# A change to a kernel

A Trainium2 kernel in raw Bass. Each change is traced through the code before it is run; then its result is given, and at the end why.

## The inputs

From the reference program:

~~~python
kernel_name = 'mk_vit_tower_d4_tok_img512_r4_fbfe20'
~~~

The reference program's inputs, by name, type and shape:

~~~text
x: float32 [64, 3, 96, 96]
L0_tok_w: float32 [128, 768]
L0_tok_b: float32 [128]
L0_attn_w_qkv: float32 [384, 128]
L0_attn_w_proj: float32 [128, 128]
L0_attn_b_proj: float32 [128]
L0_attn_ln_gamma: float32 [128]
L0_attn_ln_beta: float32 [128]
L0_ffn_rw: float32 [7, 128]
L0_ffn_rb: float32 [7]
L0_ffn_w1: float32 [8, 128, 512]
L0_ffn_b1: float32 [8, 512]
L0_ffn_w2: float32 [8, 512, 128]
L0_ffn_b2: float32 [8, 128]
L1_attn_W_in: float32 [128, 772]
L1_attn_conv_w: float32 [512, 4]
L1_attn_conv_b: float32 [512]
L1_attn_dt_bias: float32 [4]
L1_attn_A_log: float32 [4]
L1_attn_D_skip: float32 [4]
L1_attn_gnorm_w: float32 [256]
L1_attn_W_out: float32 [256, 128]
L1_attn_n1_g: float32 [128]
L1_attn_n1_b: float32 [128]
L1_attn_ffn_w1: float32 [128, 512]
L1_attn_ffn_b1: float32 [512]
L1_attn_ffn_w2: float32 [512, 128]
L1_attn_ffn_b2: float32 [128]
L1_attn_n3_g: float32 [128]
L1_attn_n3_b: float32 [128]
L1_ffn_Wr: float32 [128, 8]
L1_ffn_br: float32 [8]
L1_ffn_W1: float32 [8, 128, 512]
L1_ffn_b1: float32 [8, 512]
L1_ffn_W2: float32 [8, 512, 128]
L1_ffn_b2: float32 [8, 128]
L2_attn_WQ: float32 [8, 128, 64]
L2_attn_WV: float32 [8, 128, 64]
L2_attn_WU: float32 [512, 128]
L2_ffn_Wg: float32 [128, 8]
L2_ffn_W1: float32 [8, 128, 256]
L2_ffn_b1: float32 [8, 256]
L2_ffn_W2: float32 [8, 256, 128]
L2_ffn_b2: float32 [8, 128]
L3_attn_wq: float32 [8, 64, 16]
L3_attn_wk: float32 [8, 64, 16]
L3_attn_wv: float32 [8, 64, 16]
L3_attn_wo: float32 [128, 512]
L3_attn_gamma: float32 [128]
L3_attn_beta: float32 [128]
L3_ffn_r_w1: float32 [128, 32]
L3_ffn_r_b1: float32 [32]
L3_ffn_r_w2: float32 [32, 3]
L3_ffn_r_b2: float32 [3]
L3_ffn_wq0: float32 [128, 128]
L3_ffn_wk0: float32 [128, 128]
L3_ffn_wv0: float32 [128, 128]
L3_ffn_wo0: float32 [128, 128]
L3_ffn_wq1: float32 [128, 128]
L3_ffn_wk1: float32 [128, 64]
L3_ffn_wv1: float32 [128, 64]
L3_ffn_wo1: float32 [128, 128]
L3_ffn_wq2: float32 [128, 128]
L3_ffn_wk2: float32 [128, 16]
L3_ffn_wv2: float32 [128, 16]
L3_ffn_wo2: float32 [128, 128]
~~~

## The kernel

This version passes the check below. Parts that the changes do not touch are left out, as marked.

~~~python
from contextlib import ExitStack, contextmanager
import numpy as np
import concourse.bass as bass
from concourse import mybir
F32 = mybir.dt.float32
BF16 = mybir.dt.bfloat16
F32R = mybir.dt.float32r
ALU = mybir.AluOpType
ACT = mybir.ActivationFunctionType
AX = mybir.AxisListType.X
BATCH = 64
S = 36
D = 128
# ... lines 14 to 16 left out
P = TB * S
G = -(-BATCH // TB)
NH = 8
HD = 16
SLOT = 32
QUAD = 4
CHUNKS = [(c, min(QUAD, G - c)) for c in range(0, G, QUAD)]
NT = BATCH * S // 128
# ... lines 25 to 27 left out
def steps(eng, step, depth, count=G):
# ... lines 29 to 36 left out
def live(t, k, count=G):
    return not isinstance(t, int) or 0 <= t - k < count
def at_least(eng, sem, value):
    if not isinstance(value, int) or value > 0:
        eng.wait_ge(sem, value)
class Shared:
    pass
def keep_busy(pe, m, psum, n):
    for _ in range(n):
        pe.matmul(psum[:, 0:256], m.ident, m.const[:, 0:256], start=True, stop=True, skip_group_check=True)
class Weights:
    def __init__(self, wv, scale, wqk=None, wo=None, own=None, factors=None):
        self.wqk, self.wv, self.wo, self.scale, self.own, self.factors = wqk, wv, wo, scale, own, factors
        self.fold = factors is not None
@contextmanager
def semaphores(nc, prefix, again=None):
    made = []
    with ExitStack() as ctx:
        def sem(name):
            made.append((again or ctx).enter_context(nc.semaphore(f"{prefix}_{name}")))
            return made[-1]
        yield sem
        if again is None:
            with nc.Block() as block:
                @block.gpsimd
                def _(pool):
                    for s in made:
                        pool.sem_clear(s)
def patch_phase(nc, m, io):
    with ExitStack() as ctx:
        sem = ctx.enter_context(semaphores(nc, "tok"))
        loaded = [sem(f"loaded{c}") for c in range(len(CHUNKS))]
# ... lines 69 to 78 left out
        block = ctx.enter_context(nc.Block())
        @block.sync
        def _(sp):
            sp.dma_start(m.const[:, :], io["const"]).then_inc(w_loaded, 16)
            sp.dma_start(tokw[:, :], io["tokw"]).then_inc(w_loaded, 16)
            for n, (c, k) in enumerate(CHUNKS[0::2]):
                sp.dma_start(pats[:, :, c * P:(c + k) * P], io["patches"][:, :, c * P:(c + k) * P]).then_inc(loaded[2 * n], 16)
# ... lines 86 to 96 left out
            def turn(n):
                c, k = CHUNKS[n]
                pe.wait_ge(biased, n + 1)
                at_least(pe, h_ready, n - 1)
                for g in range(k):
                    mm = pe.transpose(m.bank[2 + n % 2][0:P, g * D:(g + 1) * D],
                                      hT[:, n % 2, g * P:(g + 1) * P], m.ident[:, :])
                mm.then_inc(turned, 1)
# ... lines 105 to 125 left out
        def _(dve):
            for n, (c, k) in enumerate(CHUNKS):
                dve.wait_ge(turned, n + 1)
                dve.tensor_copy(m.H[:, c * D:(c + k) * D], m.bank[2 + n % 2][0:P, 0:k * D]).then_inc(h_ready, 1)
            dve.wait_ge(h_ready, len(CHUNKS))
# ... lines 131 to 139 left out
    depth = 7 if post_norm else 6
    marked = spare and not post_norm
    with ExitStack() as ctx:
        sem = ctx.enter_context(semaphores(nc, name))
        sb = lambda s, shape, dt=F32: ctx.enter_context(nc.sbuf_tensor(f"{name}_{s}", shape, dt))
        w_loaded = sem("w_loaded")
        stat_chain = sem("stat_chain")
        var_eps = sem("var_eps")
        rstd_ready = sem("rstd_ready")
        xn_ready = sem("xn_ready")
        xt_psum = sem("xt_psum")
        xt_ready = sem("xt_ready")
# ... lines 152 to 165 left out
        y_psum = sem("y_psum")
# ... lines 167 to 172 left out
        bn6 = sb("bn6", [P, 2, 6])
        mv = sb("mv", [P, 2, 2])
        ve = sb("ve", [P, 2, 1])
        rstd = sb("rstd", [P, 2, 1])
# ... lines 177 to 181 left out
        shift = sb("shift", [P, 2, NH])
# ... lines 183 to 207 left out
            h_done = sem("h_done")
# ... lines 209 to 218 left out
        block = ctx.enter_context(nc.Block())
        @block.sync
        def _(sp):
            if not w.fold:
                sp.dma_start(wqk[:, :, :], w.wqk).then_inc(w_loaded, 16)
                sp.dma_start(wo[:, :, :], w.wo).then_inc(w_loaded, 16)
            else:
                sp.dma_start(wqk[:, 0, 0:256], w.own).then_inc(w_loaded, 16)
                sp.dma_start(f_in[:, :], w.factors).then_inc(w_loaded, 16)
            if w.wv is not None:
                sp.dma_start(wv[:, :, :], w.wv).then_inc(w_loaded, 16)
            if early is not None:
                early(sp)
# ... lines 232 to 521 left out
def group_statistics(dve, src, bn6, mv, done):
    for c, k in CHUNKS:
        for g in range(c, c + k):
            dve.bn_stats(bn6[:, g, :], src[:, g * D:(g + 1) * D])
        dve.drain()
        for g in range(c, c + k):
            ins = dve.bn_aggr(mv[:, g, :], bn6[:, g, :])
        ins.then_inc(done, 1)
def inverse_deviations(pool, m, mv, rstd, stats_ready, var_eps, rstd_ready):
    for n, (c, k) in enumerate(CHUNKS):
        pool.wait_ge(stats_ready, n + 1)
        r = rstd[:, c:c + k]
        pool.tensor_tensor(r, mv[:, c:c + k, 1:2].rearrange("p g c -> p (g c)"), m.eps[0:P, :].broadcast_to([P, k]), ALU.add).then_inc(var_eps, 1)
        pool.wait_ge(var_eps, n + 1)
        pool.tensor_tensor(r, r, m.mhalf[0:P, :].broadcast_to([P, k]), ALU.pow).then_inc(rstd_ready, 1)
def prepare_phase(nc, m, name, router=None, bias=None, means=False, tiled=False, rows=None, raw_rows=None):
    width, count = (128, NT) if tiled else (P, G)
    with ExitStack() as ctx:
        sem = ctx.enter_context(semaphores(nc, name, m.kept))
# ... lines 541 to 547 stand in the diff
        xt_ready = sem("xt_ready")
        lg_psum = sem("lg_psum")
        done = sem("done")
# ... lines 551 to 557 stand in the diff
        def _(sp):
            if router is not None:
                sp.dma_start(wr[:, :], router).then_inc(w_loaded, 16)
            if raw_rows is not None:
                for c, k in CHUNKS:
                    sp.dma_start(raw_rows[c * P:(c + k) * P, :].rearrange("(g p) d -> p g d", p=P),
                                 m.H[:, c * D:(c + k) * D].rearrange("p (g d) -> p g d", d=D)).then_inc(rows_stored, 16)
            if rows is not None:
                for n, (c, k) in enumerate(CHUNKS):
                    sp.wait_ge(xn_ready, n + 1)
                    sp.dma_start(rows[c * P:(c + k) * P, :].rearrange("(g p) d -> p g d", p=P),
# ... lines 569 to 575 stand in the diff
                pe.wait_ge(w_loaded, 16)
            def route(n):
                c, k = CHUNKS[n]
                pe.wait_ge(xt_ready, n + 1)
# ... lines 580 to 586 stand in the diff
                    mm = pe.transpose(m.bank[n % 2][:, g * P:(g + 1) * P], m.XN[:, (c + g) * D:(c + g + 1) * D], m.ident[0:P, 0:P])
                mm.then_inc(xt_psum, 1)
                if router is not None and n:
                    route(n - 1)
            if router is not None:
# ... lines 592 to 610 stand in the diff
                    dve.tensor_reduce(m.MEANS[:, c * TB:(c + k) * TB], m.XT[:, c * P:(c + k) * P].rearrange("p (b s) -> p b s", s=S),
                                      AX, ALU.add).then_inc(done, 1)
                dve.wait_ge(done, len(CHUNKS))
            if router is not None:
                dve.wait_ge(lg_psum, 1)
                dve.tensor_tensor(m.LG[0:width, 0:count * 8].rearrange("p (g e) -> p g e", e=8),
                                  m.bank[2][0:width, 0:count * 8].rearrange("p (g e) -> p g e", e=8),
                                  bias.unsqueeze(1).broadcast_to([width, count, 8]), ALU.add).then_inc(done, 1)
                dve.wait_ge(done, 1)
# ... lines 620 to 634 left out
def tree_gates(m, sem, sb):
    own, sig = sem("gate_chain"), sem("gate_sigmoid")
# ... lines 637 to 641 left out
    def last(dve):
# ... lines 643 to 646 left out
        for i in range(2):
            up = (left, right)[i][:, :, 0:1]
# ... lines 649 to 653 left out
def best_gates(m, sem, sb, best):
    own, own2, exped, shifted = sem("gate_start"), sem("gate_chain"), sem("gate_exped"), sem("gate_shifted")
    top, tot = sb("top", [128, NT]), sb("tot", [128, NT])
    pr, one, two, tmp = (sb(s, [128, NT, 8]) for s in ("pr", "one", "two", "tmp"))
    shape = [128, NT, 8]
    gate = m.GATE[:, :].rearrange("p (g e) -> p g e", e=8)
    wide = lambda x: x[:, :].unsqueeze(2).broadcast_to(shape)
# ... lines 661 to 686 left out
PARTS = [(0, 0), (0, 1), (1, 0)]
def experts_phase(nc, m, name, w1, w2, b1, func, experts, chunks, b2=None, dst=None, gates=None):
    W, count, blocks = (P, G, CHUNKS) if b2 is None else (128, NT, BLOCKS)
    nb = len(blocks)
    before = 0 if b2 is None else 1
    every = before + experts * nb
    with ExitStack() as ctx:
        sem = ctx.enter_context(semaphores(nc, name))
        sb = lambda s, shape, dt=F32: ctx.enter_context(nc.sbuf_tensor(f"{name}_{s}", shape, dt))
        w1_loaded = [sem("w1_loaded0"), sem("w1_loaded1")]
        loaded = [sem("loaded0"), sem("loaded1")]
        b_loaded = sem("b_loaded")
        hid_psum = sem("hid_psum")
        hid_ready = sem("hid_ready")
        w_high = sem("w_high")
        w_split = sem("w_split")
        x_split = sem("x_split")
        y_psum = sem("y_psum")
        y_used = sem("y_used")
        w1s = sb("w1s", [128, 2, chunks * 128])
        w2s = sb("w2s", [128, 2, chunks * 128])
        b1s = sb("b1s", [128, 2, chunks])
        w1p = sb("w1p", [128, 2, 2, chunks * 128], F32R)
        xp = sb("xp", [128, 2, count * W], F32R)
        hid = sb("hid", [128, 2, chunks, QUAD * W])
# ... lines 712 to 719 left out
            h_done = sem("h_done")
# ... lines 721 to 724 left out
        block = ctx.enter_context(nc.Block())
# ... lines 726 to 759 left out
                def up(n):
                    c0, k = blocks[n]
                    for c in range(chunks):
                        i = n * chunks + c
                        if i >= 4:
                            pe.wait_ge(hid_ready, e * (nb * chunks) + (i - 3))
                        for a, b in PARTS:
                            mm = pe.matmul(m.quad_bank[:, i % 4, 0:k * W], w1p[:, u, a, c * 128:(c + 1) * 128],
                                           xp[:, b, c0 * W:(c0 + k) * W], start=((a, b) == PARTS[0]), stop=((a, b) == PARTS[-1]))
                        mm.then_inc(hid_psum, 1)
                def down(n):
                    c0, k = blocks[n]
                    pe.wait_ge(hid_ready, e * (nb * chunks) + (n + 1) * chunks)
                    if n == 0:
                        at_least(pe, y_used, e * nb + before)
                    elif n > 1:
                        pe.wait_ge(y_used, e * nb + (n - 1 + before))
                    for g in range(k):
                        for c in range(chunks):
                            mm = pe.matmul(m.bank[n % 2][0:W, g * D:(g + 1) * D], hid[:, n % 2, c, g * W:(g + 1) * W],
                                           w2s[:, u, c * 128:(c + 1) * 128], start=(c == 0), stop=(c == chunks - 1))
                    mm.then_inc(y_psum, 1)
# ... lines 782 to 894 left out
ES = 8
ROUTE = {}
for _name, _width in (("before", P), ("ones", 8 * G), ("full", NT), ("tile", 43), ("slot", 128), ("high", 2 * G), ("low", 2 * G), ("real", 1)):
# ... lines 898 to 900 left out
def sorted_experts_phase(nc, m, name, io, func, chunks, best, stored, x_rows, y_rows):
    hid_n = chunks * 128
# ... lines 903 to 906 left out
    with ExitStack() as ctx:
        sem = ctx.enter_context(semaphores(nc, name))
        sb = lambda s, shape, dt=F32: ctx.enter_context(nc.sbuf_tensor(f"{name}_{s}", shape, dt))
# ... lines 910 to 913 left out
        kept = lambda n: m.kept.enter_context(nc.semaphore(f"{name}_{n}"))
        gathered = [kept(f"gathered{b}") for b in range(XB)]
        scattered = [kept(f"scattered{b}") for b in range(YB)]
        xt_psum, xt_ready = sem("xt_psum"), sem("xt_ready")
        staged, hid_psum, hid_ready = sem("staged"), sem("hid_psum"), sem("hid_ready")
        y_psum, y_done = sem("y_psum"), sem("y_done")
        loaded = [sem(f"loaded{n}") for n in range(len(CHUNKS))]
        h_done = sem("h_done")
        rt = sb("rt", [128, ROUTE_WIDTH])
        const = lambda n, p=P: rt[0:p, ROUTE[n][0]:ROUTE[n][0] + ROUTE[n][1]]
# ... lines 924 to 930 left out
        one = [sb(f"one{k}", [P, ES, G]) for k in range(best)]
        both = sb("both", [P, ES, G]) if best == 2 else one[0]
# ... lines 933 to 945 left out
        src = sb("src", [128, tiles], mybir.dt.uint32)
        dst = sb("dst", [128, tiles], mybir.dt.uint32)
# ... lines 948 to 951 left out
        hid = sb("hid", [128, 2, hid_n])
        ys = sb("ys", [128, YB, D])
        y = sb("y", [P, best, G * D])
        block = ctx.enter_context(nc.Block())
        em = lambda x: x[:, :, :].rearrange("p e g -> p g e")
        shape = [P, G, ES]
        wide = lambda x: x.unsqueeze(2).broadcast_to(shape)
# ... lines 959 to 1010 left out
            def turn(j):
                pe.wait_ge(gathered[j % XB], 16 * (j // XB + 1))
                at_least(pe, xt_ready, j - 1)
                pe.transpose(m.bank[2 + j % 2][:, 0:128], xs[:, j % XB, :], m.ident[:, :]).then_inc(xt_psum, 1)
            def up(j):
                pe.wait_ge(xt_ready, j + 1)
                pe.wait_ge(staged, j + 1)
                for h in range(halves):
                    at_least(pe, hid_ready, j * halves + h - 3)
                    for c in range(2):
                        n = (2 * h + c) * 128
                        mm = pe.matmul(m.quad_bank[:, (j * halves + h) % 4, c * 128:(c + 1) * 128], w1t[:, j % 3, n:n + 128],
                                       xT[:, j % 2, :], start=True, stop=True)
                    mm.then_inc(hid_psum, 1)
            def down(j):
                pe.wait_ge(hid_ready, (j + 1) * halves)
                at_least(pe, y_done, j - 1)
                for c in range(chunks):
                    mm = pe.matmul(m.bank[j % 2][:, 0:D], hid[:, j % 2, c * 128:(c + 1) * 128], w2t[:, j % 3, c * 128:(c + 1) * 128],
                                   start=(c == 0), stop=(c == chunks - 1))
                mm.then_inc(y_psum, 1)
# ... lines 1032 to 1054 left out
        def _(dve):
# ... lines 1056 to 1158 left out
            for n, (c, k) in enumerate(CHUNKS):
                dve.wait_ge(loaded[n], 16 * best * (1 + (c + k == G)))
                for i in range(best):
                    if i:
                        dve.wait_ge(h_done, n * best + i)
                    for g in range(c, c + k):
                        rows = last if g == G - 1 else P
                        h = m.H[0:rows, g * D:(g + 1) * D]
                        ins = dve.scalar_tensor_tensor(out=h, in0=y[0:rows, i, g * D:(g + 1) * D], scalar=gate[0:rows, i, g:g + 1],
# ... lines 1168 to 1174 left out
def time_steps(nc, m):
    with ExitStack() as ctx:
        sb = lambda s, shape: ctx.enter_context(nc.sbuf_tensor(f"dt_{s}", shape, F32))
        sem = ctx.enter_context(semaphores(nc, "dt", m.kept))
        own = sem("chain")
# ... lines 1180 to 1183 left out
        block = ctx.enter_context(nc.Block())
        @block.scalar
        def _(act):
            act.activation(a[:, :], m.small("A_log"), ACT.Exp).then_inc(exped, 1)
            act.wait_ge(absolute, 1)
            act.activation(u[:, :], r[:, :], ACT.Exp, scale=-1.0).then_inc(exped, 1)
# ... lines 1190 to 1206 left out
def state_space_phase(nc, m, io):
    with ExitStack() as ctx:
        sem = ctx.enter_context(semaphores(nc, "ss"))
        sb = lambda s, shape, dt=F32: ctx.enter_context(nc.sbuf_tensor(f"ss_{s}", shape, dt))
# ... lines 1211 to 1228 left out
        y_psum = sem("y_psum")
# ... lines 1230 to 1239 left out
        stats = sem("stats")
        eps_added = sem("eps_added")
        rstd_ready = sem("rstd_ready")
        normed = sem("normed")
# ... lines 1244 to 1249 stand in the diff
        half = sb("half", [128, 20])
        wtap = sb("wtap", [128, TAPS, 512])
# ... lines 1252 to 1272 left out
        bn6 = sb("bn6", [P, 2, 6])
        mv = sb("mv", [P, 2, 2])
        ve = sb("ve", [P, 2, 1])
# ... lines 1276 to 1282 stand in the diff
            for dst, src in ((win, io["ss_win"]), (ch, io["ss_ch"]), (drow, io["ss_drow"])):
                sp.dma_start(dst[:, :], src).then_inc(w_loaded, 16)
            sp.dma_start(wout[:, :, :], io["ss_wout"]).then_inc(w_loaded, 16)
            sp.dma_start(wtap[:, :, :], io["ss_taps"]).then_inc(w_loaded, 16)
        @block.gpsimd
        def _(pool):
            def step(t, par):
                q = 1 - par
                if live(t, 1):
                    g = t - 1
                    at_least(pool, z_psum, g - 1)
                    pool.tensor_copy(xTs[:, q, :], m.XT[:, bass.ts(g, P)]).then_inc(xts_ready, 1)
                if live(t, 5):
                    g = t - 5
                    pool.wait_ge(normed, g + 1)
                    at_least(pool, t_psum, g - 1)
                    pool.tensor_tensor(tt[:, q, :], yt[:, q, :], m.row("n1_g"), ALU.mult).then_inc(scaled, 1)
                    pool.wait_ge(scaled, g * 3 + 1)
                    pool.tensor_tensor(tt[:, q, :], tt[:, q, :], m.row("n1_b"), ALU.add).then_inc(scaled, 1)
                    pool.wait_ge(scaled, g * 3 + 2)
                    pool.tensor_tensor(m.T[:, bass.ts(g, D)], tt[:, q, :], m.row("ffn_b2"), ALU.add).then_inc(scaled, 1)
# ... lines 1304 to 1328 left out
        def _(pe):
            pe.wait_ge(w_loaded, 80)
            pe.wait_ge(prepared, 4)
            def step(t, par):
# ... lines 1333 to 1354 left out
                if live(t, 3):
# ... lines 1356 to 1362 left out
                    mm.then_inc(y_psum, 1)
# ... lines 1364 to 1377 left out
                        mm = pe.matmul(o_bank[0:P, 0:D], yT[:, c * P:(c + 1) * P], wout[:, c, :], start=(c == 0), stop=(c == 1))
                    mm.then_inc(o_psum, 1)
# ... lines 1380 to 1387 stand in the diff
            act.wait_ge(prepared, 4)
            def step(t, par):
                q = 1 - par
                if live(t, 2):
# ... lines 1392 to 1399 left out
                    act.activation(xc[:, par, :], m.bank[3][0:P, 0:CW + P], ACT.Copy).then_inc(xc_ready, 1)
                    act.wait_ge(z_psum, g + 1)
                    at_least(act, yz_ready, g - 1)
                    act.activation(zs[:, par, :], m.bank[1][0:P, 0:CW], ACT.Tanh, scale=0.5).then_inc(z_tanh, 1)
                if live(t, 4):
# ... lines 1405 to 1407 left out
                    act.activation(yT[:, :], m.bank[0][:, 0:2 * P], ACT.Copy).then_inc(yt_ready, 1)
                if live(t, 0):
# ... lines 1410 to 1412 left out
                    for c in range(4):
                        x = m.bank[2][:, c * P:(c + 1) * P]
                        act.activation(cv[:, par, c, :], x, ACT.Identity, scale=0.5, bias=half[:, 16 + c:17 + c])
                        th_c = act.activation(th[:, par, c, :], x, ACT.Tanh, scale=0.5, bias=half[:, 16 + c:17 + c])
# ... lines 1417 to 1421 left out
                    at_least(act, ssq_ready, g)
                    act.activation(sq[:, :], yz[:, q, :], ACT.Square, accum_out=ssq[:, q, :]).then_inc(ssq_ready, 1)
# ... lines 1424 to 1430 stand in the diff
            dve.memset(xp[:, :, :, 0:TAPS - 1].rearrange("p a b k -> p (a b) k"), 0.0).then_inc(prepared, 1)
            dve.wait_ge(w_loaded, 80)
            dve.tensor_tensor(wtap[:, :, :], wtap[:, :, :], win[:, CW:CW + 512].unsqueeze(1).broadcast_to([128, TAPS, 512]),
# ... lines 1434 to 1437 left out
            dve.drain().then_inc(prepared, 1)
            dve.wait_ge(prepared, 4)
            def step(t, par):
                q = 1 - par
                if live(t, 0):
                    g = t
# ... lines 1444 to 1449 stand in the diff
                    at_least(dve, xc_psum, g - 1)
                    dve.scalar_tensor_tensor(out=sx[:, q, :, :].rearrange("p c j -> p (c j)"), in0=th[:, q, :, :].rearrange("p c j -> p (c j)"),
                                             scalar=1.0, in1=cv[:, q, :, :].rearrange("p c j -> p (c j)"), op0=ALU.add, op1=ALU.mult).then_inc(silu, 1)
                    at_least(dve, seg_psum, g - 1)
                    dve.tensor_tensor(cum[:, q, :, :], m.upto.unsqueeze(1).broadcast_to([P, NS, P]),
                                      m.DTA[:, bass.ds(g * 8, NS)].unsqueeze(2).broadcast_to([P, NS, P]), ALU.mult).then_inc(cum_ready, 1)
                if live(t, 2):
                    g = t - 2
                    dve.wait_ge(xc_ready, g + 1)
                    at_least(dve, mix_ready, g)
                    dve.tensor_tensor(cbm[:, :], xc[:, par, CW:CW + P], m.upto, ALU.mult).then_inc(masked, 1)
                    at_least(dve, y_psum, g - 1)
                    dve.tensor_tensor(xdt[:, par, :].rearrange("p (n c) -> p n c", n=NS), xc[:, par, 0:CW].rearrange("p (n c) -> p n c", n=NS),
                                      m.DT[:, bass.ds(g * 8, NS)].unsqueeze(2).broadcast_to([P, NS, 64]), ALU.mult).then_inc(xdt_ready, 1)
                    dve.wait_ge(decay, g + 1)
                    dve.wait_ge(masked, g + 1)
                    dve.tensor_tensor(M[:, par, :, :], L[:, :, :], cbm[:, :].unsqueeze(1).broadcast_to([P, NS, P]), ALU.mult).then_inc(mix_ready, 1)
# ... lines 1467 to 1469 left out
                if live(t, 5):
                    g = t - 5
                    dve.wait_ge(rstd_ready, g + 1)
                    dve.tensor_scalar(yt[:, q, :], yt[:, q, :], mv[:, q, 0:1], rstd[:, q, :], ALU.subtract, ALU.mult).then_inc(normed, 1)
                if live(t, 3):
                    g = t - 3
                    dve.wait_ge(y_psum, g + 1)
# ... lines 1477 to 1484 left out
                if live(t, 4):
# ... lines 1486 to 1488 left out
                    at_least(dve, normed, g - 1)
                    at_least(dve, scaled, (g - 2) * 3 + 1) if not isinstance(t, int) or g > 1 else None
                    dve.scalar_tensor_tensor(out=yt[:, par, :], in0=o_bank[0:P, 0:D], scalar=rms[:, par, :],
                                             in1=m.XN[:, bass.ts(g, D)], op0=ALU.mult, op1=ALU.add).then_inc(sum_ready, 1)
                    dve.wait_ge(sum_ready, g + 1)
                    at_least(dve, eps_added, g - 1)
                    dve.bn_stats(bn6[:, par, :], yt[:, par, :]).then_inc(stats, 1)
# ... lines 1496 to 1542 stand in the diff
    while real % parts:
        parts += 1
    part = real // parts
    with ExitStack() as ctx:
        sem = ctx.enter_context(semaphores(nc, "bn", m.kept))
        sb = lambda s, shape: ctx.enter_context(nc.sbuf_tensor(f"bn_{s}", shape, F32))
        own = sem("own")
        stats_ready = sem("stats_ready")
        pool_own = sem("pool_own")
        rstd_ready = sem("rstd_ready")
# ... lines 1553 to 1556 left out
        bn6, mv, ve, rstd = sb("bn6", [128, parts, 6]), sb("mv", [128, 2]), sb("ve", [128, 1]), sb("rstd", [128, 1])
        scale, shift = sb("scale", [128, 1]), sb("shift", [128, 1])
        block = ctx.enter_context(nc.Block())
        @block.gpsimd
        def _(pool):
            pool.wait_ge(stats_ready, 1)
            pool.tensor_tensor(ve[:, :], mv[:, 1:2], m.eps, ALU.add).then_inc(pool_own, 1)
            pool.wait_ge(pool_own, 1)
            pool.tensor_tensor(rstd[:, :], ve[:, :], m.mhalf, ALU.pow).then_inc(rstd_ready, 1)
        @block.tensor
        def _(pe):
            for n, (c, k) in enumerate(CHUNKS):
                pe.wait_ge(relued, n + 1)
                at_least(pe, h_ready, n - 1)
                for g in range(k):
                    mm = pe.transpose(m.bank[n % 2][0:P, g * D:(g + 1) * D], m.YT[:, (c + g) * P:(c + g + 1) * P], m.ident[:, :])
                mm.then_inc(turned, 1)
        @block.scalar
        def _(act):
            act.wait_ge(affine_ready, 1)
            for n, (c, k) in enumerate(CHUNKS):
                y = m.YT[:, c * P:(c + k) * P]
                act.activation(y, y, ACT.Relu, scale=scale[:, :], bias=shift[:, :]).then_inc(relued, 1)
# ... lines 1580 to 1595 left out
SETS = 3
# ... lines 1597 to 1602 left out
def routes_phase(nc, m):
    B = G * TB
    with ExitStack() as ctx:
        sem = ctx.enter_context(semaphores(nc, "rt", m.kept))
        sb = lambda s, shape: ctx.enter_context(nc.sbuf_tensor(f"rt_{s}", shape, F32))
        psum = sem("psum")
        hid_ready = sem("hid_ready")
        shifted = sem("shifted")
        exped = sem("exped")
        own = sem("own")
        chosen = sem("chosen")
        placed = sem("placed")
        const = lambda n, p=B: m.rw[0:p, RW[n][0]:sum(RW[n])]
        hid = sb("hid", [128, B])
        lg, pr, one, tmp = (sb(n, [B, 1, SETS]) for n in ("lg", "pr", "one", "tmp"))
# ... lines 1618 to 1624 left out
        block = ctx.enter_context(nc.Block())
        wide = lambda x: x[:, :].unsqueeze(2).broadcast_to([B, 1, SETS])
# ... lines 1627 to 1643 left out
        def _(act):
            act.wait_ge(m.rw_loaded, 16)
            act.wait_ge(psum, 1)
            act.activation(hid[:, :], m.bank[0][:, 0:B], ACT.Relu, scale=1.0 / S, bias=const("b1", 128)).then_inc(hid_ready, 1)
            act.wait_ge(shifted, 1)
            act.activation(pr[:, 0, :], lg[:, 0, :], ACT.Exp).then_inc(exped, 1)
# ... lines 1650 to 1685 left out
def routed_attention_phase(nc, m, name, io, rows, stored, out):
    scale = HD ** -0.5
# ... lines 1688 to 1690 left out
    depth = 4
    with ExitStack() as ctx:
        sem = ctx.enter_context(semaphores(nc, name))
        sb = lambda s, shape, dt=F32: ctx.enter_context(nc.sbuf_tensor(f"{name}_{s}", shape, dt))
        kept = lambda n: m.kept.enter_context(nc.semaphore(f"{name}_{n}"))
# ... lines 1696 to 1701 left out
        xt_psum, xt_ready = sem("xt_psum"), sem("xt_ready")
# ... lines 1703 to 1708 left out
        y_psum, y_done = sem("y_psum"), sem("y_done")
# ... lines 1710 to 1719 left out
        shift = sb("shift", [P, 2, NH])
# ... lines 1721 to 1733 left out
        block = ctx.enter_context(nc.Block())
        @block.sync
        def _(sp):
            def load(j, dst, src, loaded, used_up, cols):
                if 0 <= j < NG:
                    e = sp.value_load(m.SET_OF[0:1, j:j + 1], min_val=0, max_val=SETS - 1)
                    if j > 1:
                        sp.wait_ge(used_up, j - 1)
                    sp.dma_start(dst[:, j % 2, :], src[bass.ds(e, 1)].rearrange("e p n -> p (e n)")).then_inc(loaded[j % 2], 16)
            for j in range(NG + 3):
                load(j, wqk, io[name + "_wqk"], wqk_loaded, qk_psum, 512)
                load(j - 1, wv, io[name + "_wv"], wv_loaded, v_psum, 128)
                load(j - 3, wo, io[name + "_wo"], wo_loaded, y_psum, 256)
# ... lines 1747 to 1860 left out
        def _(act):
# ... lines 1862 to 1867 left out
            def exponentials(g, u, half):
# ... lines 1869 to 1871 left out
                for n in range(4 * half, 4 * half + 4):
                    e = act.activation(E[:, u, n, :], scores[:, n // tiles, n % tiles, :], ACT.Exp, scale=scale,
                                       bias=shift[:, u, n:n + 1], accum_out=total[:, u, n:n + 1])
# ... lines 1875 to 1949 left out
def build(nc, io, out):
    with ExitStack() as ctx:
        m = Shared()
        m.kept = ctx
        m.bank = [ctx.enter_context(nc.psum_tensor(f"bank{b}", [128, 512], F32)) for b in range(4)]
        m.quad_bank = ctx.enter_context(nc.psum_tensor("quad_bank", [128, 4, 512], F32))
        m.H = ctx.enter_context(nc.sbuf_tensor("H", [P, G * D], F32))
        m.const = ctx.enter_context(nc.sbuf_tensor("const", list(io["const"].shape), F32))
        m.cols = ctx.enter_context(nc.sbuf_tensor("cols", list(io["cols"].shape), F32))
        m.rows = ctx.enter_context(nc.sbuf_tensor("rows", list(io["rows"].shape), F32))
        m.bconst = ctx.enter_context(nc.sbuf_tensor("bconst", list(io["bconst"].shape), BF16))
        m.XN = ctx.enter_context(nc.sbuf_tensor("XN", [P, G * D], F32))
        m.row = lambda n, p=P: m.rows[0:p, ROWS.index(n) * D:(ROWS.index(n) + 1) * D]
        m.small = lambda n, w=8, p=P: m.row("small", p)[:, SMALL[n]:SMALL[n] + w]
        m.rank = m.small("rank", p=128)
        m.XT = ctx.enter_context(nc.sbuf_tensor("XT", [128, G * P], F32))
        m.LG = ctx.enter_context(nc.sbuf_tensor("LG", [128, G * 8], F32))
        m.TLG = m.LG[:, 0:NT * 8].rearrange("p (t e) -> p t e", e=8)
        m.GATE = ctx.enter_context(nc.sbuf_tensor("GATE", [128, NT * 8], F32))
        m.ident = m.const[:, 0:128]
        m.mhalf = m.const[:, 128:129]
        m.eps = m.const[:, 129:130]
# ... lines 1972 to 1981 stand in the diff
        m.ROW_OF = ctx.enter_context(nc.sbuf_tensor("ROW_OF", [P, 2, NG], mybir.dt.uint32))
        m.SET_OF = ctx.enter_context(nc.sbuf_tensor("SET_OF", [1, NG], mybir.dt.int32))
        m.MEANS = ctx.enter_context(nc.sbuf_tensor("MEANS", [128, G * TB], F32))
# ... lines 1985 to 1988 left out
        m.col = lambda n: m.cols[:, COLS.index(n):COLS.index(n) + 1]
# ... lines 1990 to 1992 left out
        prepare_phase(nc, m, "p0", io["f0_router"], m.small("rb0", p=128), tiled=True)
        experts_phase(nc, m, "f0", io["f0_w1"], io["f0_w2"], io["f0_b1"], ACT.Gelu, 8, 4, io["f0_b2"], gates=tree_gates)
# ... lines 1995 to 2004 stand in the diff
        prepare_phase(nc, m, "p3", io["f2_router"], m.small("none", p=128), tiled=True)
        experts_phase(nc, m, "f2", io["f2_w1"], io["f2_w2"], io["f2_b1"], ACT.Gelu_apprx_tanh, 8, 2, io["f2_b2"], gates=lambda *a: best_gates(*a, 2))
        w = Weights(None, 64 ** -0.5, own=io["a2_own"], factors=io["a2_factors"])
# ... lines 2008 to 2010 left out
        rows = nc.dram_tensor("a3_rows", (G * P, 2 * D), F32).ap()
        stored = prepare_phase(nc, m, "p4", means=True, rows=rows[:, 0:D], raw_rows=rows[:, D:2 * D])
# ... lines 2013 to 2019 left out
def head_rows(w):
    z = np.zeros((2, 4, SLOT, w.shape[1]), w.dtype)
    z[:, :, 0:HD] = w.reshape(2, 4, HD, w.shape[1])
    return z.reshape(2, 128, w.shape[1]).transpose(1, 0, 2)
def laid_out(a):
    f = np.float32
    x = a["x"]
    pad = np.zeros((G * TB, 3, 6, 16, 6, 16), f)
    pad[:BATCH] = x.reshape(BATCH, 3, 6, 16, 6, 16)
    pats = pad.transpose(1, 3, 5, 0, 2, 4).reshape(KC, 128, G * P).transpose(1, 0, 2)
# ... lines 2030 to 2037 stand in the diff
    const[0:P, 131:131 + P] = same & (tok[:, None] > tok[None, :])
    const[0:P, 131 + P:131 + 2 * P] = same & (tok[:, None] <= tok[None, :])
# ... lines 2040 to 2044 left out
    small = np.zeros(D, f)
# ... lines 2046 to 2048 left out
    rows = [a["L0_attn_b_proj"], a["L0_attn_ln_gamma"], a["L0_attn_ln_beta"], small] + [a["L1_attn_" + n] for n in ("n1_g", "n1_b", "n3_g", "n3_b", "ffn_b2")]
# ... lines 2050 to 2073 left out
    for n, w1, b1, w2, b2 in (("f0", "L0_ffn_w1", "L0_ffn_b1", "L0_ffn_w2", "L0_ffn_b2"),
                              ("f1", "L1_ffn_W1", "L1_ffn_b1", "L1_ffn_W2", "L1_ffn_b2"),
                              ("f2", "L2_ffn_W1", "L2_ffn_b1", "L2_ffn_W2", "L2_ffn_b2")):
        e, hid = a[b1].shape
# ... lines 2078 to 2161 left out
~~~

## The check

Each version is built for the chip and then run in the instruction-level simulator with its race detector on. The run must end, and the outputs must be finite and agree with the reference within bounds. A version can fail by a data race, a semaphore race, a deadlock, NaN or inf, wrong values, a read of memory that it has not written, or a refusal by the build. The simulator fills memory that was never written with NaN and refuses most reads of bytes that still belong to an earlier tile. The race detector takes semaphore waits and drains, with what follows from them, as order. Queue order serves between TensorE's matmuls and transposes, except in the row-tile case below; on another engine it does not order a compute instruction's write after an earlier compute instruction's read, whatever the distance. It also counts as data races, when nothing orders them, two engines on one PSUM bank and 32-partition quadrant, reads included; two matmuls from different row tiles of one tiling mode into one bank and quadrant; and two Pool instructions in which different Q7 cores both read or both write the same 16 partitions, the cores being counted from each operand's start partition. A wait on an engine's compute instruction covers its earlier compute instructions. Most reads of SBUF or PSUM bytes last written under another tensor's name are refused, padding included.

## Change 1, to the kernel above

~~~diff
--- before.py
+++ after.py
@@ -541,7 +541,7 @@
         sb = lambda s, shape, dt=F32: ctx.enter_context(nc.sbuf_tensor(f"{name}_{s}", shape, dt))
         w_loaded = sem("w_loaded")
         stats_ready = sem("stats_ready")
-        var_eps = sem("var_eps")
+        steps_done = sem("steps_done")
         rstd_ready = sem("rstd_ready")
         xn_ready = sem("xn_ready")
         xt_psum = sem("xt_psum")
@@ -551,7 +551,7 @@
         rows_stored = sem("rows_stored") if rows is not None else None
         bn6 = sb("bn6", [P, G, 6])
         mv = sb("mv", [P, G, 2])
-        rstd = sb("rstd", [P, G])
+        scale, shift = sb("scale", [P, G]), sb("shift", [P, G])
         wr = sb("wr", [128, 8]) if router is not None else None
         block = ctx.enter_context(nc.Block())
         @block.sync
@@ -569,7 +569,16 @@
                                  m.XN[:, c * D:(c + k) * D].rearrange("p (g d) -> p g d", d=D)).then_inc(rows_stored, 16)
         @block.gpsimd
         def _(pool):
-            inverse_deviations(pool, m, mv, rstd, stats_ready, var_eps, rstd_ready)
+            for n, (c, k) in enumerate(CHUNKS):
+                col = lambda i: mv[:, c:c + k, i:i + 1].rearrange("p g c -> p (g c)")
+                r, b = scale[:, c:c + k], shift[:, c:c + k]
+                pool.wait_ge(stats_ready, n + 1)
+                pool.tensor_tensor(r, col(1), m.eps[0:P, :].broadcast_to([P, k]), ALU.add).then_inc(steps_done, 1)
+                pool.wait_ge(steps_done, n * 3 + 1)
+                pool.tensor_tensor(r, r, m.mhalf[0:P, :].broadcast_to([P, k]), ALU.pow).then_inc(steps_done, 1)
+                pool.tensor_tensor(b, col(0), m.minus[0:P, :].broadcast_to([P, k]), ALU.mult).then_inc(steps_done, 1)
+                pool.wait_ge(steps_done, n * 3 + 3)
+                pool.tensor_tensor(b, b, r, ALU.mult).then_inc(rstd_ready, 1)
         @block.tensor
         def _(pe):
             if router is not None:
@@ -580,7 +589,9 @@
                 for t in range(c * P // width, min((c + k) * P // width, count)):
                     mm = pe.matmul(m.bank[2][0:width, t * 8:(t + 1) * 8], m.XT[:, t * width:(t + 1) * width], wr[:, :], start=True, stop=True)
                 return mm
+            keep_busy(pe, m, m.quad_bank[:, 0, :], 10)
             for n, (c, k) in enumerate(CHUNKS):
+                keep_busy(pe, m, m.quad_bank[:, 0, :], 1)
                 pe.wait_ge(xn_ready, n + 1)
                 at_least(pe, xt_ready, n - 1)
                 for g in range(k):
@@ -592,19 +603,23 @@
                 route(len(CHUNKS) - 1).then_inc(lg_psum, 1)
         @block.scalar
         def _(act):
-            for n, (c, k) in enumerate(CHUNKS):
+            def copy(n):
+                c, k = CHUNKS[n]
                 act.wait_ge(xt_psum, n + 1)
                 act.activation(m.XT[:, c * P:(c + k) * P], m.bank[n % 2][:, 0:k * P], ACT.Copy).then_inc(xt_ready, 1)
+            for n, (c, k) in enumerate(CHUNKS):
+                act.wait_ge(rstd_ready, n + 1)
+                for g in range(c, c + k):
+                    ins = act.activation(m.XN[:, g * D:(g + 1) * D], m.H[:, g * D:(g + 1) * D], ACT.Identity,
+                                         scale=scale[:, g:g + 1], bias=shift[:, g:g + 1])
+                ins.then_inc(xn_ready, 1)
+                if n:
+                    copy(n - 1)
+            copy(len(CHUNKS) - 1)
         @block.vector
         def _(dve):
             group_statistics(dve, m.H, bn6, mv, stats_ready)
-            dve.wait_ge(stats_ready, len(CHUNKS))
-            for n, (c, k) in enumerate(CHUNKS):
-                dve.wait_ge(rstd_ready, n + 1)
-                for g in range(c, c + k):
-                    ins = dve.tensor_scalar(m.XN[:, g * D:(g + 1) * D], m.H[:, g * D:(g + 1) * D], mv[:, g, 0:1],
-                                            rstd[:, g:g + 1], ALU.subtract, ALU.mult)
-                ins.then_inc(xn_ready, 1)
+            dve.wait_ge(xn_ready, len(CHUNKS))
             if means:
                 for n, (c, k) in enumerate(CHUNKS):
                     dve.wait_ge(xt_ready, n + 1)
@@ -1244,6 +1259,7 @@
         scaled = sem("scaled")
         t_psum = sem("t_psum")
         t_ready = sem("t_ready")
+        t_split = sem("t_split")
         win = sb("win", [128, 6 * 128])
         wout = sb("wout", [128, 2, D])
         ch = sb("ch", [128, 24])
@@ -1276,7 +1292,7 @@
         rstd = sb("rstd", [P, 2, 1])
         tt = sb("tt", [P, 2, D])
         seg_bank, y_bank, o_bank, t_bank = (m.quad_bank[:, b, :] for b in range(4))
-        depth = 7
+        depth = 8
         block = ctx.enter_context(nc.Block())
         @block.sync
         def _(sp):
@@ -1380,8 +1396,8 @@
                 if live(t, 6):
                     g = t - 6
                     pe.wait_ge(scaled, g * 3 + 2)
-                    at_least(pe, t_ready, g)
-                    pe.transpose(t_bank[:, 0:P], tt[:, par, :], m.ident[0:P, 0:P]).then_inc(t_psum, 1)
+                    at_least(pe, t_split, g - 1)
+                    pe.transpose(t_bank[:, par * P:(par + 1) * P], tt[:, par, :], m.ident[0:P, 0:P]).then_inc(t_psum, 1)
             steps(pe, step, depth)
         @block.scalar
         def _(act):
@@ -1424,7 +1440,7 @@
                 if live(t, 6):
                     g = t - 6
                     act.wait_ge(t_psum, g + 1)
-                    act.activation(m.XT[:, bass.ts(g, P)], t_bank[:, 0:P], ACT.Copy).then_inc(t_ready, 1)
+                    act.activation(m.XP[:, 0, bass.ts(g, P)], t_bank[:, par * P:(par + 1) * P], ACT.Copy).then_inc(t_ready, 1)
             steps(act, step, depth)
         @block.vector
         def _(dve):
@@ -1444,6 +1460,10 @@
                     at_least(dve, xbc_psum, g - 1)
                     dve.tensor_scalar(xp[:, par, :, TAPS - 1:PADDED], m.XT[:, bass.ts(g, P)].rearrange("p (b s) -> p b s", s=S),
                                       1.0, None, ALU.mult).then_inc(padded, 1)
+                if live(t, 7):
+                    g = t - 7
+                    dve.wait_ge(t_ready, g + 1)
+                    dve.tensor_tensor(m.XP[:, 1, bass.ts(g, P)], t_bank[:, q * P:(q + 1) * P], m.XP[:, 0, bass.ts(g, P)], ALU.subtract).then_inc(t_split, 1)
                 if live(t, 1):
                     g = t - 1
                     dve.wait_ge(cv_ready, g + 1)
@@ -1496,47 +1516,180 @@
                     dve.drain()
                     dve.bn_aggr(mv[:, par, :], bn6[:, par, :]).then_inc(stats, 1)
             steps(dve, step, depth)
-def close_phase(nc, m):
+def ffn_phase(nc, m, io, rows):
+    nb = len(CHUNKS)
+    hid_n = 4 * 128
     with ExitStack() as ctx:
-        sem = ctx.enter_context(semaphores(nc, "cl", m.kept))
-        sb = lambda s, shape: ctx.enter_context(nc.sbuf_tensor(f"cl_{s}", shape, F32))
-        stats_ready = sem("stats_ready")
-        var_eps = sem("var_eps")
-        rstd_ready = sem("rstd_ready")
-        normed = sem("normed")
-        scaled = sem("scaled")
+        sem = ctx.enter_context(semaphores(nc, "fs", m.kept))
+        sb = lambda s, shape, dt=F32: ctx.enter_context(nc.sbuf_tensor(f"fs_{s}", shape, dt))
+        w1_loaded, loaded = sem("w1_loaded"), sem("loaded")
+        w_high, w_split = sem("w_high"), sem("w_split")
         moved = sem("moved")
-        h_done = sem("h_done")
-        bn6, mv, rstd = sb("bn6", [P, G, 6]), sb("mv", [P, G, 2]), sb("rstd", [P, G])
+        hid_psum, hid_ready, y_psum, t_sum = sem("hid_psum"), sem("hid_ready"), sem("y_psum"), sem("t_sum")
+        t_stats, t_steps, t_rstd, t_normed, t_scaled = sem("t_stats"), sem("t_steps"), sem("t_rstd"), sem("t_normed"), sem("t_scaled")
+        h_sum, h_stats, h_steps, h_rstd = sem("h_sum"), sem("h_stats"), sem("h_steps"), sem("h_rstd")
+        xn_ready, xt_psum, xt_ready, lg_psum, lg_ready = sem("xn_ready"), sem("xt_psum"), sem("xt_ready"), sem("lg_psum"), sem("lg_ready")
+        rows_stored = sem("rows_stored")
+        w1s, w2s = sb("w1s", [128, hid_n]), sb("w2s", [128, hid_n])
+        b1s = sb("b1s", [128, 4])
+        wr = sb("wr", [128, 8])
+        w1p = sb("w1p", [128, 2, hid_n], F32R)
+        hid = sb("hid", [128, 2, 4, QUAD * P])
+        t_bn, h_bn = sb("t_bn", [P, G, 6]), sb("h_bn", [P, G, 6])
+        t_mv, h_mv = sb("t_mv", [P, G, 2]), sb("h_mv", [P, G, 2])
+        t_scale, h_scale = sb("t_scale", [P, G]), sb("h_scale", [P, G])
+        t_shift, h_shift = sb("t_shift", [P, G]), sb("h_shift", [P, G])
         wide = lambda row, k: m.row(row).unsqueeze(1).broadcast_to([P, k, D])
         block = ctx.enter_context(nc.Block())
+        @block.sync
+        def _(sp):
+            sp.dma_start(w1s[:, :], io["fs_w1"].rearrange("e p n -> (e p) n")).then_inc(w1_loaded, 16)
+            sp.dma_start(b1s[:, :], io["fs_b1"].rearrange("e p n -> (e p) n")).then_inc(loaded, 16)
+            sp.dma_start(w2s[:, :], io["fs_w2"].rearrange("e p n -> (e p) n")).then_inc(loaded, 16)
+            sp.dma_start(wr[:, :], io["f1_router"]).then_inc(loaded, 16)
+            for n, (c, k) in enumerate(CHUNKS):
+                sp.wait_ge(xn_ready, n + 1)
+                sp.dma_start(rows[c * P:(c + k) * P, :].rearrange("(g p) d -> p g d", p=P),
+                             m.XN[:, c * D:(c + k) * D].rearrange("p (g d) -> p g d", d=D)).then_inc(rows_stored, 16)
         @block.gpsimd
         def _(pool):
-            inverse_deviations(pool, m, mv, rstd, stats_ready, var_eps, rstd_ready)
-            for n, (c, k) in enumerate(CHUNKS):
-                pool.wait_ge(normed, n + 1)
-                x = m.T[:, c * D:(c + k) * D].rearrange("p (g d) -> p g d", d=D)
-                pool.tensor_tensor(x, x, wide("n3_g", k), ALU.mult).then_inc(scaled, 1)
+            pool.wait_ge(w1_loaded, 16)
+            pool.tensor_tensor(w1p[:, 0, :], w1s[:, :], m.one.broadcast_to([128, hid_n]), ALU.mult).then_inc(w_high, 1)
+            pool.wait_ge(w_high, 1)
+            pool.tensor_tensor(w1p[:, 1, :], w1s[:, :], w1p[:, 0, :], ALU.subtract).then_inc(w_split, 1)
+            def scale_shift(n, mv, scale, shift, stats, own, ready):
+                c, k = CHUNKS[n]
+                col = lambda i: mv[:, c:c + k, i:i + 1].rearrange("p g c -> p (g c)")
+                s, b = scale[:, c:c + k], shift[:, c:c + k]
+                pool.wait_ge(stats, n + 1)
+                pool.tensor_tensor(s, col(1), m.eps[0:P, :].broadcast_to([P, k]), ALU.add).then_inc(own, 1)
+                pool.wait_ge(own, n * 3 + 1)
+                pool.tensor_tensor(s, s, m.mhalf[0:P, :].broadcast_to([P, k]), ALU.pow).then_inc(own, 1)
+                pool.tensor_tensor(b, col(0), m.minus[0:P, :].broadcast_to([P, k]), ALU.mult).then_inc(own, 1)
+                pool.wait_ge(own, n * 3 + 3)
+                pool.tensor_tensor(b, b, s, ALU.mult).then_inc(ready, 1)
+            for s in range(nb + 4):
+                if 0 <= s - 2 < nb:
+                    scale_shift(s - 2, t_mv, t_scale, t_shift, t_stats, t_steps, t_rstd)
+                if 0 <= s - 3 < nb:
+                    scale_shift(s - 3, h_mv, h_scale, h_shift, h_stats, h_steps, h_rstd)
+                if 0 <= s - 2 < nb:
+                    c, k = CHUNKS[s - 2]
+                    pool.wait_ge(t_normed, s - 1)
+                    x = m.T[:, c * D:(c + k) * D].rearrange("p (g d) -> p g d", d=D)
+                    pool.tensor_tensor(x, x, wide("n3_g", k), ALU.mult).then_inc(t_scaled, 1)
+        @block.tensor
+        def _(pe):
+            def up(n):
+                c0, k = CHUNKS[n]
+                for c in range(4):
+                    i = n * 4 + c
+                    if i >= 4:
+                        pe.wait_ge(hid_ready, i - 3)
+                    for a, b in PARTS:
+                        mm = pe.matmul(m.quad_bank[:, i % 4, 0:k * P], w1p[:, a, c * 128:(c + 1) * 128],
+                                       m.XP[:, b, c0 * P:(c0 + k) * P], start=((a, b) == PARTS[0]), stop=((a, b) == PARTS[-1]))
+                    mm.then_inc(hid_psum, 1)
+            def down(n):
+                c0, k = CHUNKS[n]
+                pe.wait_ge(hid_ready, (n + 1) * 4)
+                if n > 1:
+                    pe.wait_ge(t_sum, n - 1)
+                for g in range(k):
+                    for c in range(4):
+                        mm = pe.matmul(m.bank[n % 2][0:P, g * D:(g + 1) * D], hid[:, n % 2, c, g * P:(g + 1) * P],
+                                       w2s[:, c * 128:(c + 1) * 128], start=(c == 0), stop=(c == 3))
+                mm.then_inc(y_psum, 1)
+            def turn(n):
+                c, k = CHUNKS[n]
+                pe.wait_ge(xn_ready, n + 1)
+                at_least(pe, xt_ready, n)
+                for g in range(k):
+                    mm = pe.transpose(m.bank[3][:, g * P:(g + 1) * P], m.XN[:, (c + g) * D:(c + g + 1) * D], m.ident[0:P, 0:P])
+                mm.then_inc(xt_psum, 1)
+            def route(n):
+                c, k = CHUNKS[n]
+                pe.wait_ge(xt_ready, n + 1)
+                for g in range(c, c + k):
+                    mm = pe.matmul(m.bank[2][0:P, g * 8:(g + 1) * 8], m.XT[:, g * P:(g + 1) * P], wr[:, :], start=True, stop=True)
+                mm.then_inc(lg_psum, 1)
+            keep_busy(pe, m, m.quad_bank[:, 0, :], 10)
+            pe.wait_ge(w_split, 1)
+            pe.wait_ge(loaded, 48)
+            for s in range(nb + 4):
+                if s < nb:
+                    up(s)
+                if 0 <= s - 4 < nb:
+                    turn(s - 4)
+                if 0 <= s - 1 < nb:
+                    down(s - 1)
+                if 0 <= s - 4 < nb:
+                    route(s - 4)
+        @block.scalar
+        def _(act):
+            act.wait_ge(loaded, 48)
+            def gelu(n):
+                c0, k = CHUNKS[n]
+                for c in range(4):
+                    act.wait_ge(hid_psum, n * 4 + c + 1)
+                    if n > 1 and c == 0:
+                        act.wait_ge(y_psum, n - 1)
+                    act.activation(hid[:, n % 2, c, 0:k * P], m.quad_bank[:, (n * 4 + c) % 4, 0:k * P], ACT.Gelu,
+                                   bias=b1s[:, c:c + 1]).then_inc(hid_ready, 1)
+            def norm(n, dst, src, scale, shift, ready, normed):
+                c, k = CHUNKS[n]
+                act.wait_ge(ready, n + 1)
+                for g in range(c, c + k):
+                    a = act.activation(dst[:, g * D:(g + 1) * D], src[:, g * D:(g + 1) * D], ACT.Identity,
+                                       scale=scale[:, g:g + 1], bias=shift[:, g:g + 1])
+                a.then_inc(normed, 1)
+            for s in range(nb + 4):
+                if 0 <= s - 4 < nb:
+                    norm(s - 4, m.XN, m.H, h_scale, h_shift, h_rstd, xn_ready)
+                if s < nb:
+                    gelu(s)
+                if 0 <= s - 4 < nb:
+                    c, k = CHUNKS[s - 4]
+                    act.wait_ge(xt_psum, s - 3)
+                    act.activation(m.XT[:, c * P:(c + k) * P], m.bank[3][:, 0:k * P], ACT.Copy).then_inc(xt_ready, 1)
+                if 0 <= s - 2 < nb:
+                    norm(s - 2, m.T, m.T, t_scale, t_shift, t_rstd, t_normed)
         @block.vector
         def _(dve):
-            group_statistics(dve, m.T, bn6, mv, stats_ready)
             for c, k in CHUNKS:
                 h = m.H[:, c * D:(c + k) * D].rearrange("p (g d) -> p g d", d=D)
                 ins = dve.tensor_tensor(h, h, wide("n3_b", k), ALU.add)
             ins.then_inc(moved, 1)
-            dve.wait_ge(stats_ready, len(CHUNKS))
-            for n, (c, k) in enumerate(CHUNKS):
-                dve.wait_ge(rstd_ready, n + 1)
+            dve.wait_ge(moved, 1)
+            def statistics(n, src, bn6, mv, done):
+                c, k = CHUNKS[n]
                 for g in range(c, c + k):
-                    x = m.T[:, g * D:(g + 1) * D]
-                    ins = dve.tensor_scalar(x, x, mv[:, g, 0:1], rstd[:, g:g + 1], ALU.subtract, ALU.mult)
-                ins.then_inc(normed, 1)
-            dve.wait_ge(moved, 1)
-            for n, (c, k) in enumerate(CHUNKS):
-                dve.wait_ge(scaled, n + 1)
-                h = m.H[:, c * D:(c + k) * D]
-                dve.tensor_tensor(h, h, m.T[:, c * D:(c + k) * D], ALU.add).then_inc(h_done, 1)
-            dve.wait_ge(h_done, len(CHUNKS))
+                    dve.bn_stats(bn6[:, g, :], src[:, g * D:(g + 1) * D])
+                dve.drain()
+                for g in range(c, c + k):
+                    ins = dve.bn_aggr(mv[:, g, :], bn6[:, g, :])
+                ins.then_inc(done, 1)
+            for s in range(nb + 4):
+                if 0 <= s - 2 < nb:
+                    c, k = CHUNKS[s - 2]
+                    dve.wait_ge(y_psum, s - 1)
+                    x = m.T[:, c * D:(c + k) * D]
+                    dve.tensor_tensor(x, x, m.bank[(s - 2) % 2][0:P, 0:k * D], ALU.add).then_inc(t_sum, 1)
+                    dve.wait_ge(t_sum, s - 1)
+                    statistics(s - 2, m.T, t_bn, t_mv, t_stats)
+                if 0 <= s - 3 < nb:
+                    c, k = CHUNKS[s - 3]
+                    dve.wait_ge(t_scaled, s - 2)
+                    h = m.H[:, c * D:(c + k) * D]
+                    dve.tensor_tensor(h, h, m.T[:, c * D:(c + k) * D], ALU.add).then_inc(h_sum, 1)
+                    dve.wait_ge(h_sum, s - 2)
+                    statistics(s - 3, m.H, h_bn, h_mv, h_stats)
+            dve.wait_ge(lg_psum, nb)
+            dve.tensor_tensor(m.LG[0:P, 0:G * 8].rearrange("p (g e) -> p g e", e=8),
+                              m.bank[2][0:P, 0:G * 8].rearrange("p (g e) -> p g e", e=8),
+                              m.small("br").unsqueeze(1).broadcast_to([P, G, 8]), ALU.add).then_inc(lg_ready, 1)
+            dve.wait_ge(lg_ready, 1)
+    return rows_stored
 def batch_norm_phase(nc, m):
     real = BATCH * S
     parts = -(-real // 512)
@@ -1972,10 +2125,12 @@
         m.inv_cw = m.const[:, 130:131]
         m.later = m.const[0:P, 131:131 + P]
         m.one = m.const[:, 131 + 2 * P:132 + 2 * P]
+        m.minus = m.const[:, 132 + 2 * P:133 + 2 * P]
         m.upto = m.const[0:P, 131 + P:131 + 2 * P]
         m.T = ctx.enter_context(nc.sbuf_tensor("T", [P, G * D], F32))
         m.DT = ctx.enter_context(nc.sbuf_tensor("DT", [P, G * 8], F32))
         m.DTA = ctx.enter_context(nc.sbuf_tensor("DTA", [P, G * 8], F32))
+        m.XP = ctx.enter_context(nc.sbuf_tensor("XP", [128, 2, G * P], F32R))
         m.YT = ctx.enter_context(nc.sbuf_tensor("YT", [128, G * P], F32))
         m.rw = ctx.enter_context(nc.sbuf_tensor("rw", list(io["rt_w"].shape), F32))
         m.rw_loaded = ctx.enter_context(nc.semaphore("rw_loaded"))
@@ -1995,10 +2150,8 @@
         prepare_phase(nc, m, "p1", io["ss_router"], m.small("dt_bias"))
         time_steps(nc, m)
         state_space_phase(nc, m, io)
-        experts_phase(nc, m, "fs", io["fs_w1"], io["fs_w2"], io["fs_b1"], ACT.Gelu, 1, 4, None, m.T)
-        close_phase(nc, m)
         x_rows, y_rows = (nc.dram_tensor(f"f1_{n}", (G * P, D), F32).ap() for n in ("x_rows", "y_rows"))
-        stored = prepare_phase(nc, m, "p2", io["f1_router"], m.small("br"), rows=x_rows)
+        stored = ffn_phase(nc, m, io, x_rows)
         sorted_experts_phase(nc, m, "f1", io, ACT.Gelu, 4, 1, stored, x_rows, y_rows)
         w = Weights(None, 64 ** -0.5, io["a1_wqk"], io["a1_wo"])
         attention_phase(nc, m, "a1", w, hd=64)
@@ -2030,8 +2183,9 @@
     r = {}
     r["patches"] = pats
     r["tokw"] = a["L0_tok_w"].T.reshape(KC, 128, D).transpose(1, 0, 2).reshape(128, KC * D)
-    const = np.zeros((128, 132 + 2 * P), f)
+    const = np.zeros((128, 133 + 2 * P), f)
     const[:, 131 + 2 * P] = 1.0
+    const[:, 132 + 2 * P] = -1.0
     tok = np.arange(P)
     same = tok[:, None] // S == tok[None, :] // S
     const[:, 130] = 1.0 / CW
~~~

### Trace

1. Hunks in order.
- `prepare_phase`: `var_eps` becomes `steps_done`; `rstd` becomes `scale`, `shift` [P, G].
- Pool there: four `tensor_tensor` per chunk, three on `steps_done`, one on `rstd_ready`; reads `m.minus`.
- PE there: `keep_busy` into `quad_bank[:, 0, 0:256]`.
- ScalarE there: normalises `H` into `XN`, increments `xn_ready`, interleaves `copy`.
- VectorE there: normalisation removed; waits `xn_ready`.
- `state_space_phase`: new `t_split`, depth 8; the transpose goes to `t_bank[:, par*P:(par+1)*P]` after `t_split >= g-1`; ScalarE copies it to `XP[:, 0]`; VectorE at stage 7 writes `XP[:, 1]` from `t_bank`.
- `close_phase` is replaced by `ffn_phase`: banks 0 to 3, `quad_bank`, new semaphores.
- `build`: `m.minus`, `m.XP` [128, 2, G*P] F32R, `ffn_phase` replaces three phases; `const` gains a column of -1.

2. Constants. The line for `TB` is left out. P = TB*36 ≤ 128, and four groups of P must fit 512 columns; TB = 3 gives P = 108, G = 22, six chunks (4,4,4,4,4,2). `bank[2][0:P, 0:G*8]` is then 176 columns.

3. `prepare_phase`, Pool. Chunk 0: add (steps 1), wait ≥ 1, pow (2), `b = mean * -1` (3), wait ≥ 3, `b*r`. Chunk 1: add gives 4, wait ≥ 4, wait ≥ 6. Chunk 5: waits 16 and 18. Is `b*r` ordered after both producers? `pool.wait_ge(steps_done, n * 3 + 3)` covers them. All SBUF operands start at partition 0, so each Q7 core keeps its own 16 partitions. `m.minus` is column 132+2P of a `const` now 133+2P wide, loaded whole by `sp.dma_start(m.const[:, :], ...)`. The result is x*rstd − mean*rstd, the same function. Closed.

4. `prepare_phase`, ScalarE and PE. ScalarE order: norm(0), norm(1), copy(0), norm(2), copy(1), and so on. PE chunk n waits `xn_ready ≥ n+1` and `xt_ready ≥ n-1`. Chunk 2 needs copy(0), which needs only `xt_psum ≥ 1`. `route(n-1)` needs copy(n-1), which ScalarE issues after norm(n), and norm(n) waits on Pool alone, behind copy(n-2), which needs only `xt_psum ≥ n-1`. No cycle. `keep_busy` writes `quad_bank` bank 0, which no printed instruction of another engine touches in this phase. The removed `dve.wait_ge(stats_ready, ...)` guarded VectorE's own reads of `mv`, which are gone. `dve.wait_ge(xn_ready, 6)` is the final count.

5. `state_space_phase`, `t_bank`. `t_bank` is `m.quad_bank[:, 3, :]`, 512 fp32 = 2048 bytes per partition, one bank. Slot 0 is columns 0 to 107 (bytes 0 to 431), slot 1 is columns 108 to 215 (bytes 432 to 863). Both slots lie in that bank, and all three engines access all 128 partitions, so all four quadrants.
Accesses per group g:
- PE: `at_least(pe, t_split, g - 1)`, transpose into slot g%2, `t_psum` becomes g+1.
- ScalarE: `act.wait_ge(t_psum, g + 1)`, reads the slot, `t_ready` becomes g+1.
- VectorE: `dve.wait_ge(t_ready, g + 1)`, reads the slot, `t_split` becomes g+1.

The body of `steps` is left out; with `par` = t%2, group g = t−6 uses `par`, and at t = g+7 `q` = 1−par is the same slot. The indices agree.

6. Is the bytes' reuse ordered? Transpose g overwrites the slot of group g−2. `t_split ≥ g-1` means VectorE finished g−2, which followed ScalarE's copy of g−2. For g = 2 the wait is `t_split ≥ 1`, the end of group 0. The byte-level write-after-read is closed by that line.

7. Is the bank's use ordered? Run it by hand.
- g = 0 (t = 6): PE writes slot 0; ScalarE reads it after `t_psum ≥ 1`.
- g = 1 (t = 7): `at_least(pe, t_split, 0)` waits for nothing (skipped, or met at 0). PE writes slot 1. VectorE at its step t = 7 reads slot 0 of the same bank after `t_ready ≥ 1`.
- The old line `at_least(pe, t_ready, g)` is removed, so nothing on `t_ready` holds PE either.

Does another chain order transpose 1 against VectorE's subtract of group 0? Transpose 1 waits `scaled ≥ 1*3+2`. Pool produces that after `normed ≥ 2`. VectorE increments `normed` for g = 1 under `live(t, 5)`, at t = 6. The subtract of group 0 stands in VectorE's step t = 7, later than that. So the chain `normed → scaled → transpose` does not pass through the subtract.
PE's other waits in step 7 are partly left out. VectorE's results of step 7 serve stages that PE takes one step later or more in the printed lines: `padded` for g = t, `silu` and `cum_ready` for g = t−1, `mix_ready` for g = t−2 against PE's `live(t, 3)`. No printed wait ties PE's step 7 to VectorE's step 7.
In the other direction: the subtract of group 0 waits `t_ready ≥ 1`, which follows `t_psum ≥ 1`, transpose 0 only. Before it in the step stands only the `live(t, 0)` block, waiting `xbc_psum ≥ t-1`, an earlier PE step. So the subtract is not after transpose 1.
The Trainium skill, "PSUM — Partial Sum Buffer", states that two engines on one bank and quadrant collide even at disjoint columns, reads included, and that guards go by bank, not address. The check counts this as a data race.

8. Middle and last trips. g = 10: PE waits `t_split ≥ 9` (group 8 done) and writes slot 0 while VectorE's read of group 9 in slot 1 is unordered. A second pair exists on the last trip: ScalarE's copy of group 21 waits only `t_psum ≥ 22`, against VectorE's read of group 20. g = 21: PE waits `t_split ≥ 20`; group 20's subtract is still free. The missing order is present on every trip from g = 1.

9. New operands. The subtract has one PSUM input (`t_bank`) and one SBUF input (`XP[:, 0]`, written by ScalarE, ordered by `t_ready`). F32R outputs mirror `xp` and `w1p` of `experts_phase`, whose writing lines are left out; whether ScalarE or Pool may write F32R, the Trainium skill does not say. `XP` adds 2*2376*4 = 19008 bytes per partition for the whole kernel; the total cannot be formed. A refusal by the build stays possible.

10. `ffn_phase`, briefly. `up` reuses bank i%4 after `hid_ready ≥ i-3`. `down(n)` waits `t_sum ≥ n-1`, VectorE's read of `bank[n%2]` for chunk n−2. `turn(n)` waits `xt_ready ≥ n`, single-buffering bank 3. Bank 2 is read after `lg_psum ≥ nb`. `loaded` is waited at its full 48. `gelu(n)` waits `y_psum ≥ n-1` before rewriting `hid`. Pool order at step s: t-scale(s−2), h-scale(s−3), then `t_normed ≥ s-1`; h-stats(s−3) needs `t_scaled ≥ s-2` from Pool's step s−1, so no cycle. ScalarE's in-place norm of `T` follows `bn_stats` through `t_stats` and `t_rstd`. No fault found in the printed lines.

11. Weighing. The double-buffering of `t_bank` by columns leaves PE's write of group g unordered with VectorE's read of group g−1 in one bank, first at g = 1, and it is met before `ffn_phase` runs. It is a lack of order, so it holds on every schedule. A build refusal over space or F32R would come earlier but is only possible. The forecast is a PSUM bank conflict reported as a data race.

Verdict before the run: it fails with a data race (chance of passing: 6 in 100).

### Result

The version failed with a data race.

~~~text
PsumBankConflict: PSUM bank conflict (core 0): PE WRITE(quad_bank) and the earlier DVE READ(quad_bank) both use PSUM bank 7, partitions 0-31, and nothing orders them: the earlier instruction is DVE instruction #680 and engine PE is only synchronized with DVE instructions through #679.
Prior Instruction I-5047 : DVE TensorTensor wait:S[ss_t_ready]>=1 out=[dt.float32r@XP_set+2376:[[4752, 128], [1, 108]]] in=[dt.float32@quad_bank_set+1536:[[2048, 128], [1, 108]], dt.float32r@XP_set:[[4752, 128], [1, 108]]] op=AluOpType.subtract  update:S[ss_t_split]++1
Current Instruction I-4187 :  PE Matmult wait:S[ss_scaled]>=5 out=[dt.float32@quad_bank_set+1644:[[2048, 128], [1, 108]]] in=[dt.float32@const_set:[[349, 108], [1, 108]], dt.float32@ss_tt_set+128:[[256, 108], [1, 128]]] start_tensor_calc=True stop_tensor_calc=True is_transpose=True tile_size=(128, 128) tile_position=(0, 0)  update:S[ss_t_psum]++1
~~~

## Trying a fix

Step 7 of the trace found this fault. DVE #680 is the group 0 subtract on slot 0; the transpose that waits `ss_scaled >= 5` is group 1, writing at column 1644, slot 1 of bank 7. It needs `t_split >= 1`, but `g - 1` gives 0.

~~~diff
--- before.py
+++ after.py
@@ -1397,5 +1397,5 @@
                     g = t - 6
                     pe.wait_ge(scaled, g * 3 + 2)
-                    at_least(pe, t_split, g - 1)
+                    at_least(pe, t_split, g)
                     pe.transpose(t_bank[:, par * P:(par + 1) * P], tt[:, par, :], m.ident[0:P, 0:P]).then_inc(t_psum, 1)
             steps(pe, step, depth)
~~~

Transpose g now follows the subtract of g-1, hence also ScalarE's copy of g-1; ScalarE's copy of g inherits that order through `t_psum`, which closes step 8's second pair. The wait stands at the end of PE's printed step, and VectorE's subtract needs the copy made one step earlier and `xbc_psum` of an earlier step, so no cycle shows. `ffn_phase` has not yet been reached; its hand trace shows ordered banks, but left-out lines leave some risk. Chance of passing: 87 in 100.

The patched version passed the check.

The run confirms that `at_least(pe, t_split, g)` closes the conflict with no deadlock, and that `ffn_phase`, which the failing run had not reached, passes; the patched version was not run on a chip. The patch cures the fault. It gives up the overlap of transpose g with the subtract of group g−1, which the shared bank does not allow; the two slots no longer let transpose g start before both reads of group g−1. The printed code shows no spare bank for a second slot. The forecast's `xbc_psum` step rests on left-out lines.

## Why change 1 failed

The rule comes from the check and from the Trainium skill, "PSUM — Partial Sum Buffer": two engines on one bank and quadrant collide even at disjoint columns. In the original kernel ScalarE was the only reader of these transposes and `at_least(pe, t_ready, g)` ordered it; the change replaced that line.

A chip would be harmed too: where the two overlap, that page reports `PSUM_COLLISION` with status 1004 and mostly wrong data for colliding readers (not run).

The trace in hindsight. Step 7 decided it: it named transpose 1 against the subtract of group 0. One claim of step 7 is false: it lists `padded` for g = t among the results that PE takes a step later. The instruction before the subtract in VectorE's step 7 is the `tensor_scalar` that raises `padded` for g = 7, and PE is already synchronized through #679 at transpose 1. PE's step 7 is therefore tied to VectorE's step 7, and the tie ends one instruction short of the subtract, so the step's conclusion stands.

Step 2 guessed TB = 3; the message confirms P = 108 and G*P = 2376. Steps 5 and 7 rested on the left-out `steps` body and PE waits; the offsets 1536 and 1644 confirm the slots, and "through #679" confirms that no left-out wait reaches the subtract. Step 9's doubts on space and F32R writes are settled for the build, which accepted them.

Step 8's second pair, ScalarE's copy against VectorE's previous read, is not reported; the patched version closes it, since copy g follows transpose g, which follows `t_split ≥ g`. Step 10 found no fault in the printed lines of `ffn_phase`, and the passing run bears that out.

To carry over. When a change double-buffers a PSUM region by column offset, check whether both slots lie in one 2 KiB bank and the same quadrants. If they do, the write of group g and every other engine's read of group g−1 must be ordered, one way or the other, and so must two engines' reads of the two slots; a wait for the reads of group g−2 alone does not do it.
